# A change to a kernel

A Trainium2 kernel in raw Bass. Each change is traced through the code before it is run; then its result is given, and at the end why.

## The inputs

From the reference program:

~~~python
kernel_name = 'mk_adaln_d2_jaxref_r8_f3e6c4'
~~~

The reference program's inputs, by name, type and shape:

~~~text
L0_attn_x: float32 [1, 2048, 256]
L0_attn_Wq: float32 [256, 256]
L0_attn_Wk: float32 [256, 16]
L0_attn_Wv: float32 [256, 16]
L0_attn_Wo: float32 [256, 256]
L0_attn_bo: float32 [256]
L0_ffn_gate_weight: float32 [8, 256]
L0_ffn_wi: float32 [8, 256, 1024]
L0_ffn_wo: float32 [8, 1024, 256]
L0_c: float32 [1, 256]
L0_wmod: float32 [256, 1536]
L1_attn_W_in: float32 [256, 768]
L1_attn_b_in: float32 [768]
L1_attn_W_out: float32 [256, 256]
L1_attn_b_out: float32 [256]
L1_attn_gamma: float32 [256]
L1_attn_beta: float32 [256]
L1_ffn_gate_w: float32 [8, 256]
L1_ffn_w1: float32 [8, 512, 256]
L1_ffn_w2: float32 [8, 256, 512]
L1_ffn_w3: float32 [8, 512, 256]
L1_c: float32 [1, 256]
L1_wmod: float32 [256, 1536]
~~~

## The kernel

This version passes the check below. Parts that the changes do not touch are left out, as marked.

~~~python
import concourse.bass as bass
from concourse import mybir
from contextlib import ExitStack
FP = mybir.dt.float32
BF = mybir.dt.bfloat16
U32 = mybir.dt.uint32
ALU = mybir.AluOpType
ACT = mybir.ActivationFunctionType
AX = mybir.AxisListType
P = 128
T = 2048
D = 256
NT = T // P
KH = D // P
H, HD = 16, 16
GH = 4
NG = H // GH
QC = 512
NC = T // QC
TQ = QC // P
MODS = 6
SA, CA, GA, SB, CB, GB = range(MODS)
# ... lines 23 to 41 left out
    def step(ins):
        count[0] += 1
        ins.then_inc(sem, 1)
        eng.wait_ge(sem, count[0])
# ... lines 46 to 51 left out
        last = nc.vector.bn_stats(k.stats[:, i, :], k.x[:, i, :])
    step(last)
    for i in tiles:
        last = nc.vector.bn_aggr(k.mv[:, i, :], k.stats[:, i, :])
# ... lines 56 to 60 left out
    last = nc.vector.bn_stats(k.stats[:, i, :], k.x[:, i, :])
# ... lines 62 to 68 left out
def ln_rstd(nc, pool, k, q, var_ready, rstd_ready):
    pool.wait_ge(var_ready, q + 1)
    s = slice(TQ * q, TQ * (q + 1))
    nc.gpsimd.tensor_tensor(k.rstd[:, s], k.var[:, s], k.mhalf[:, s], ALU.pow).then_inc(rstd_ready, 1)
def ln_apply(nc, dve, step, k, q, scale, shift, rstd_ready, h_ready):
    if rstd_ready is not None:
        dve.wait_ge(rstd_ready, q + 1)
    for i in range(TQ * q, TQ * (q + 1)):
        last = nc.vector.tensor_scalar(k.h[:, i, :], k.x[:, i, :], k.mv[:, i, 0:1], k.rstd[:, i:i + 1],
                                       ALU.subtract, ALU.mult)
# ... lines 79 to 81 left out
    nc.vector.tensor_tensor(hq, hq, bcast(shift, TQ), ALU.add).then_inc(h_ready, 1)
def ln_bias(nc, dve, k, q, rstd_ready, bias_ready):
    if rstd_ready is not None:
        dve.wait_ge(rstd_ready, q + 1)
    s = slice(TQ * q, TQ * (q + 1))
    nc.vector.scalar_tensor_tensor(k.nbias[:, s], k.mv[:, s, 0], -1.0, k.rstd[:, s],
                                   ALU.mult, ALU.mult).then_inc(bias_ready, 1)
def ln_normal(nc, act, k, q, bias_ready, norm_ready):
    act.wait_ge(bias_ready, q + 1)
    for i in range(TQ * q, TQ * (q + 1)):
        last = nc.scalar.activation(k.h[:, i, :], k.x[:, i, :], ACT.Identity, bias=k.nbias[:, i:i + 1],
                                    scale=k.rstd[:, i:i + 1])
    last.then_inc(norm_ready, 1)
def normal_rows(nc, k, q, h_ready):
    for i in range(TQ * q, TQ * (q + 1)):
        last = nc.vector.tensor_scalar(k.h[:, i, :], k.x[:, i, :], k.mv[:, i, 0:1], k.rstd[:, i:i + 1],
                                       ALU.subtract, ALU.mult)
    last.then_inc(h_ready, 1)
def turned_modulated(nc, k, layer, half, out, src):
    return nc.scalar.activation(out, src, ACT.Identity, bias=k.modcol[:, layer, 0, half:half + 1],
                                scale=k.modcol[:, layer, 1, half:half + 1])
def turn_columns(nc, k, layer, bank):
    for n, row in enumerate((SB, CB)):
        for half in range(KH):
            at = P * (KH * n + half)
            last = nc.tensor.transpose(bank[:, at:at + P], k.mod[:, layer, row, P * half:P * (half + 1)], k.ident[:, :])
    return last
def column_of(bank):
    return bank.rearrange("p (n c) -> p n c", c=P)[:, :, 0]
def ln_modulate(nc, dve, step, k, q, scale, shift, norm_ready, h_ready):
    dve.wait_ge(norm_ready, q + 1)
    hq = quarter(k.h, q)
    step(nc.vector.tensor_tensor(hq, hq, bcast(scale, TQ), ALU.mult))
    nc.vector.tensor_tensor(hq, hq, bcast(shift, TQ), ALU.add).then_inc(h_ready, 1)
# ... lines 116 to 197 left out
def phase_front(nc, k, a, sem, sb):
# ... lines 199 to 206 left out
    ctx = ExitStack()
    with ctx:
# ... lines 209 to 218 left out
        modcol = sb("modcol", [P, 2, KH])
# ... lines 220 to 246 left out
        silu_done, col_done, col_ready, wk_ready = sem("f_silu_done"), sem("f_col_done"), sem("f_col_ready"), sem("f_wk_ready")
# ... lines 248 to 257 left out
        var2_ready, rstd2_ready = sem("f_var2_ready"), sem("f_rstd2_ready")
# ... lines 259 to 264 left out
        def _(pe):
# ... lines 266 to 292 left out
            def vals(r, c):
# ... lines 294 to 371 left out
            def values(u):
# ... lines 373 to 394 left out
            last.then_inc(col_done, 1)
# ... lines 396 to 400 left out
            pe.wait_ge(col_ready, 2)
# ... lines 402 to 442 left out
        def _(act):
# ... lines 444 to 448 left out
            def copy_turned(c):
                if c >= 2:
                    act.wait_ge(ring_done, at[("V", c - 2)] + 1)
                for half in range(KH):
                    act.wait_ge(tp_done, 2 * c + half + 1)
                    nc.scalar.activation(hT[:, c % 2, half, :], sc[0][:, half, :], ACT.Identity,
                                         bias=modcol[:, 0, half:half + 1], scale=modcol[:, 1, half:half + 1]).then_inc(hT_ready, 1)
            def piece(c, step, j):
                act.wait_ge(pj_done, 3 * min(c, BY_DVE) + 9 * max(0, c - BY_DVE) + 3 * step + j + 1)
                if j == 2:
                    nc.scalar.activation(ks[:, QC * c:QC * (c + 1)], pj[2], ACT.Identity, bias=kpart[:, 3:4],
                                         scale=kpart[:, 0:1]).then_inc(part_done, 1)
                else:
                    if c >= 2:
                        act.wait_ge(spilled[step], 16 * (c - 1))
                    nc.scalar.copy(parts[:, c % 2, step, j, :], pj[j]).then_inc(part_done, 1)
            def copy_mod(r, n):
                act.wait_ge(ring_done, r + 1)
                nc.scalar.copy(k.mod[:, 0, n, :], bank(r)[:, 0:D]).then_inc(ring_used[r % RING], 1)
# ... lines 468 to 477 left out
            def copy_out(s):
# ... lines 479 to 481 left out
                nc.scalar.copy(oT[c][:, g, :], ot[:, :]).then_inc(o_copied, 1)
# ... lines 483 to 486 left out
            act.wait_ge(col_ready, 2)
            act.wait_ge(const_in, 16 * 2)
            copy_turned(0)
            for c in range(NC):
# ... lines 491 to 494 left out
                if c < BY_DVE:
                    for j in range(2):
                        act.wait_ge(rest_done, 4 * c + j + 1)
                        nc.scalar.copy(parts[:, c % 2, 1, j, :], rest[:, j, :]).then_inc(part_done, 1)
                    for n in range(3, 5):
                        act.wait_ge(rest_done, 4 * c + n)
                        nc.scalar.activation(ks[:, QC * c:QC * (c + 1)], rest[:, 2, :], ACT.Identity, bias=kpart[:, 3:4],
                                             scale=kpart[:, 0:1]).then_inc(part_done, 1)
# ... lines 503 to 508 left out
            for u, (s, kt) in enumerate(units):
# ... lines 510 to 513 left out
                for pair in range(2):
                    h = place[("E", u, pair)]
                    act.wait_ge(s_done, h + 1)
                    nc.scalar.activation(prob[:, u % 2, 2 * pair:2 * pair + 2, off:QC], sc[h % 2][:, :, off:QC],
                                         ACT.Exp, scale=HD ** -0.5).then_inc(e_done, 1)
# ... lines 519 to 526 left out
        def _(dve):
# ... lines 528 to 557 left out
            def maxima(r, n):
# ... lines 559 to 568 left out
                if n + 1 == upto[s]:
# ... lines 570 to 574 left out
                    step(nc.vector.tensor_tensor(m2[:, 1, :, :], mneg[:, :, :], m2[:, 0, :, :], ALU.subtract))
# ... lines 576 to 598 left out
            def split(c):
                for j in range(2):
                    dve.wait_ge(part_done, pieces_before(c) + j + 1)
                    nc.vector.tensor_tensor(rest[:, j, :], pj[j], parts[:, c % 2, 0, j, :], ALU.subtract).then_inc(rest_done, 1)
# ... lines 603 to 605 left out
                for j in range(2):
                    dve.wait_ge(part_done, pieces_before(c) + 3 + j + 1)
                    nc.vector.tensor_tensor(parts[:, c % 2, 2, j, :], rest[:, j, :], parts[:, c % 2, 1, j, :],
                                            ALU.subtract).then_inc(low_done, 1)
# ... lines 610 to 616 left out
            dve.wait_ge(col_done, 1)
            nc.vector.tensor_copy(modcol[:, 0, :], ot[:, 0:KH]).then_inc(col_ready, 1)
            nc.vector.tensor_scalar_add(modcol[:, 1, :], ot[:, KH:2 * KH], 1.0).then_inc(col_ready, 1)
# ... lines 620 to 640 left out
            dve.wait_ge(rstd2_ready, NC)
        @block.sync
        def _(sp):
# ... lines 644 to 665 left out
            def load_queries(c, h0, h1, landed):
                for part in range(3):
                    sp.wait_ge(spilled[part], 16 * (c + 1))
                src = k.q_dram[c, :, :, :].rearrange("s (d h) n -> (s d) (h n)", d=HD)[:, QC * h0:QC * h1]
                dst = qs[:, c, :, :].rearrange("r h n -> r (h n)")[:, QC * h0:QC * h1]
                for row, count in ((0, 3 * HD), (3 * HD, 3 * HD), (6 * HD, HD)):
                    sp.dma_start(dst[row:row + count, :], src[0:count, :]).then_inc(landed, 16)
# ... lines 673 to 689 left out
        def _(pool):
# ... lines 691 to 715 left out
            def fold_gate():
# ... lines 717 to 719 left out
                for t in range(KH):
                    nc.gpsimd.tensor_tensor(wo[:, t, :], wo[:, t, :], k.mod[:, 0, GA, :], ALU.mult).then_inc(wo_ready, 1)
                nc.gpsimd.tensor_tensor(bo[:, :], bo[:, :], k.mod[:, 0, GA, :], ALU.mult).then_inc(done, 1)
# ... lines 723 to 728 left out
            def rstd2(n):
                c = done_order[n]
                pool.wait_ge(var2_ready, n + 1)
                s_ = slice(TQ * c, TQ * (c + 1))
                nc.gpsimd.tensor_tensor(k.rstd[:, s_], k.var[:, s_], k.mhalf[:, s_], ALU.pow).then_inc(rstd2_ready, 1)
            for u, (s, kt) in enumerate(units):
# ... lines 735 to 738 left out
                if u in rstd_after:
                    rstd2(rstd_after[u])
# ... lines 741 to 747 left out
            for n in range(len(rstd_after), NC):
                rstd2(n)
            pool.wait_ge(rstd2_ready, NC)
# ... lines 751 to 753 left out
MIX_LOADS = 8
HALVES = 6 * E
TURNED = [0, 1, 2, 3, 5, 4, 6, 7]
def raw_of(k, e):
    if e in (4, 7):
        return k.rot_t[:, :, :, :].rearrange("p i s n -> p (i s n)")[:, 0:3072]
    slot = {0: 4, 1: 5, 2: 6, 3: 7, 5: 4, 6: 7}[e]
    return k.flat1[:, 3072 * slot:3072 * (slot + 1)]
# ... lines 762 to 771 left out
def turn_half(nc, k, bank, n):
    raw, m, half = raw_of(k, TURNED[n // 6]), n // 2 % 3, n % 2
    for j in range(4):
        if m < 2:
            src = 1024 * m + D * j + P * half
        else:
            src = 2048 + F1 * (j % 2) + P * (2 * half + j // 2)
        last = nc.tensor.transpose(bank[:, P * j:P * (j + 1)], raw[:, src:src + P], k.ident[:, :])
    return last
BY_DVE0 = 6
IN_TAIL, AT_START, IN_SUMS, IN_MIX = 12, 24, 30, 36
# ... lines 783 to 786 left out
def load_mix(sp, k, a):
    def load(dst, src):
        sp.dma_start(dst, src).then_inc(k.mix_in, 16)
    load(k.w_in[:, :, :], a.L1_attn_W_in.rearrange("(t p) n -> p t n", p=P))
    load(k.b_kv[:, :], a.L1_attn_b_in[D:3 * D].partition_broadcast(P))
# ... lines 792 to 794 left out
    for dst, src in ((k.gamma, a.L1_attn_gamma), (k.beta, a.L1_attn_beta), (k.bq, a.L1_attn_b_in[0:D])):
        sp.dma_start(dst[:, :], src.rearrange("(t p) -> p t", p=P),
                     allow_slow_non_contiguous=True).then_inc(k.mix_in, 16)
# ... lines 798 to 806 left out
def phase_router0(nc, k, a, sem):
    NST = len(SLOT_TILES)
    ctx = ExitStack()
    with ctx:
        def sb(name, shape, dt=FP):
            return ctx.enter_context(nc.sbuf_tensor("r0_" + name, shape, dt))
        def psum(name, shape):
            return ctx.enter_context(nc.psum_tensor("r0_" + name, shape, FP))
# ... lines 815 to 827 left out
        chosen = sb("chosen", [P, NT, E], BF)
# ... lines 829 to 832 left out
        at_pos, at_blk = sb("at_pos", [P, NT, P], BF), sb("at_blk", [P, NT, NS0], BF)
        code = sb("code", [P, NT, 5, NS0], BF)
        w_part, w_left = sb("w_part", [P, 3, NT], BF), sb("w_left", [P, 2, NT])
        inv = sb("inv", [P, 5, E, NST])
        slot, taken, row = sb("slot", [P, E, NST]), sb("taken", [P, E, NST]), sb("row", [P, E, NST])
        wmod = k.flat1[:, 8192:11264].rearrange("p (t n) -> p t n", t=KH)
        gate_in, wmod_in, kept_x, kept_h = sem("r0_gate_in"), sem("r0_wmod_in"), sem("r0_kept_x"), sem("r0_kept_h")
        h_ready, gate_ready = sem("r0_h_ready"), sem("r0_gate_ready")
        col_done, col_ready = sem("r0_col_done"), sem("r0_col_ready")
# ... lines 842 to 847 left out
        block = ctx.enter_context(nc.Block())
        @block.sync
        def _(sp):
# ... lines 851 to 856 left out
            for q in range(NC):
                sp.wait_ge(h_ready, q + 1)
# ... lines 859 to 867 left out
        def _(pe):
# ... lines 869 to 882 left out
            def mod_rows(n):
                for t in range(KH):
                    last = nc.tensor.matmul(tp[n // 2][n % 2][:, :], k.mod[:, 1, GB, P * t:P * (t + 1)],
                                            wmod[:, t, QC * n:QC * (n + 1)], start=(t == 0), stop=(t == KH - 1))
                last.then_inc(rows_done, 1)
            turn_columns(nc, k, 0, plT).then_inc(col_done, 1)
            for q in range(NC):
                pe.wait_ge(h_ready, q + 1)
# ... lines 891 to 924 left out
        def _(act):
# ... lines 926 to 931 left out
            def copy_logits(q):
# ... lines 933 to 935 left out
                nc.scalar.copy(lT[0:64, q % 2, :], plT[0:64, :]).then_inc(lT_ready, 1)
            act.wait_ge(col_ready, 1)
# ... lines 938 to 944 left out
            for n in range(3):
                act.wait_ge(rows_done, n + 1)
                nc.scalar.copy(k.mod[:, 1, 2 * n:2 * n + 2, :].rearrange("p m d -> p (m d)"),
                               tp[n // 2][n % 2][:, :]).then_inc(mod_ready, 1)
        @block.vector
        def _(dve):
# ... lines 951 to 954 left out
            for q in range(NC):
                normal_rows(nc, k, q, h_ready)
                if q == 0:
                    dve.wait_ge(col_done, 1)
                    nc.vector.tensor_copy(k.modcol[:, 0, :, :].rearrange("p n t -> p (n t)"),
                                          column_of(plT[:, :])).then_inc(col_ready, 1)
# ... lines 961 to 971 left out
            tt(diff[:, :, :], logits[:, :, :], last_bcast(best[:, :], E), ALU.subtract).then_inc(diff_ready, 1)
# ... lines 973 to 980 left out
            step(tt(w_left[:, 0, :], weight[:, :], w_part[:, 0, :], ALU.subtract))
# ... lines 982 to 986 left out
            step(tt(tot[:, :, :], run[:, :, :], tot[:, :, :], ALU.subtract))
# ... lines 988 to 1000 left out
            for half in range(2):
                some = slice(NT // 2 * half, NT // 2 * (half + 1))
# ... lines 1003 to 1005 left out
            step(tt(w_left[:, 1, :], w_left[:, 0, :], w_part[:, 1, :], ALU.subtract))
# ... lines 1007 to 1016 left out
            step(stt(slot[:, :, :], inv[:, 1, :, :], float(P), inv[:, 0, :, :], ALU.mult, ALU.add))
            step(ts(row[:, :, :], slot[:, :, :], -1.0, 0.0, ALU.add, ALU.max))
            nc.vector.tensor_copy(k.tok0[:, :], row[:, :, :].rearrange("p e r -> p (e r)")).then_inc(tok_ready, 1)
            step(ts(taken[:, :, :], slot[:, :, :], 0.5, None, ALU.is_gt))
            step(ts(row[:, :, NST - 1], row[:, :, NST - 1], 2.0, upper[:, 0:1], ALU.mult, ALU.add))
            step(tt(row[:, :, :], row[:, :, :], iota_empty[:, :, :], ALU.subtract))
# ... lines 1023 to 1047 left out
def phase_experts0(nc, k, a, sem):
    NI = F0 // P
    RT = SLOT_TILES
    NST = len(RT)
    ctx = ExitStack()
    with ctx:
        pt = [ctx.enter_context(nc.psum_tensor(f"p5_t{t}", [P, QC], FP)) for t in range(KH)]
        ph = [ctx.enter_context(nc.psum_tensor(f"p5_h{s}", [P, QC], FP)) for s in range(2)]
        pw = [ctx.enter_context(nc.psum_tensor(f"p5_w{s}", [P, QC], FP)) for s in range(2)]
        ring = pt + ph + pw
        po = [ctx.enter_context(nc.psum_tensor(f"p5_o{s}", [P, D], FP)) for s in range(2)]
        wi, wo, rows = k.wi, k.wo_e, k.rows0
        gb2 = ctx.enter_context(nc.sbuf_tensor("gb2", [P, P], FP))
        gb_ready = sem("p5_gb_ready")
        gate_mag = ctx.enter_context(nc.sbuf_tensor("gate_mag", [P, 2, D], FP))
        gate_sgn = ctx.enter_context(nc.sbuf_tensor("gate_sgn", [P, 2, D], FP))
# ... lines 1064 to 1069 stand in the diff
        h_done = sem("p5_h_done")
        gelu_done = sem("p5_gelu_done")
        o_done = sem("p5_o_done")
        o_copied = sem("p5_o_copied")
        stored = [sem(f"p5_stored{s}") for s in range(2)]
        block = ctx.enter_context(nc.Block())
# ... lines 1076 to 1090 left out
        def _(pe):
# ... lines 1092 to 1132 left out
            for n in range(IN_TAIL):
# ... lines 1134 to 1139 left out
        def _(act):
            nc.scalar.activation(unread[:, :], k.rstd[:, 0:1], ACT.Gelu)
# ... lines 1142 to 1150 left out
            for n in range(0, IN_TAIL, 2):
                act.wait_ge(k.w_done, n + 1)
                nc.scalar.copy(half_of(k, n), ring[n % 6][:, :]).then_inc(k.w_act, 1)
        @block.vector
        def _(dve):
            for t in range(KH):
                rn = RT[2][1]
                nc.vector.tensor_copy(gb2[rn * t:rn * (t + 1), :],
                                      k.mod[rn * t:rn * (t + 1), 0, GB, P * t:P * (t + 1)]).then_inc(gb_ready, 1)
            dve.wait_ge(gb_ready, KH)
            step = stepper(dve, k.dve_step, k.dve_steps)
            m = k.mod[:, 1, :, :].rearrange("p (b m) d -> p b m d", b=2)
            gate = m[:, :, 2, :]
            step(nc.vector.tensor_scalar_add(m[:, :, 1, :], m[:, :, 1, :], 1.0))
            step(nc.vector.tensor_scalar(gate_sgn[:, :, :], gate, 0.0, 2.0, ALU.is_ge, ALU.mult))
# ... lines 1166 to 1173 stand in the diff
                    b = NST * e + r
                    dve.wait_ge(o_done, b + 1)
                    width, gate = (D, k.mod[:, 0, GB, :]) if rn == P else (P, gb2[:, :])
                    nc.vector.scalar_tensor_tensor(outr[:, s, r, 0:width], po[(3 * s + r) % 2][:, 0:width],
                                                   k.w0[:, b:b + 1], gate, ALU.mult, ALU.mult).then_inc(o_copied, 1)
            for n in range(1, IN_TAIL, 2):
# ... lines 1180 to 1198 left out
def phase_router1(nc, k, a, sem):
    ctx = ExitStack()
    with ctx:
        def sb(name, shape, dt=FP):
            return ctx.enter_context(nc.sbuf_tensor("r1_" + name, shape, dt))
        def psum(name, shape):
            return ctx.enter_context(nc.psum_tensor("r1_" + name, shape, FP))
# ... lines 1206 to 1217 left out
        cont, chosen = sb("cont", [P, E, NT]), sb("chosen", [P, NT, E], BF)
# ... lines 1219 to 1221 left out
        pick, slot = sb("pick", [P, 2, NT, E]), sb("slot", [P, 2 * NT])
        slot_i, blk_of, pos = sb("slot_i", [P, 2 * NT], mybir.dt.int32), sb("blk_of", [P, 2 * NT]), sb("pos", [P, 2 * NT])
        code_of = sb("code_of", [P, 2, NT, 2, NB], BF)
        cmp_b, blk_e = sb("cmp_b", [P, NB, E]), sb("blk_e", [P, NB])
        inv = sb("inv", [P, NB])
        gate_in, gate_ready, h_ready = sem("r1_gate_in"), sem("r1_gate_ready"), sem("r1_h_ready")
# ... lines 1228 to 1234 left out
        block = ctx.enter_context(nc.Block())
        @block.sync
        def _(sp):
# ... lines 1238 to 1242 left out
            sp.wait_ge(h_ready, 1)
# ... lines 1244 to 1248 left out
        def _(pe):
# ... lines 1250 to 1263 left out
            for q in range(NC):
                if q == NC - 1:
                    pe.wait_ge(h_ready, 1)
# ... lines 1267 to 1300 left out
        def _(act):
            def keep_half(n):
                act.wait_ge(k.w_done, n + 1)
                nc.scalar.copy(half_of(k, n), ring[n % 4][:, :]).then_inc(k.w_act, 1)
# ... lines 1305 to 1310 left out
            def copy_logits(q):
# ... lines 1312 to 1314 left out
                nc.scalar.copy(lT[0:64, q % 2, :], plT[0:64, :]).then_inc(lT_ready, 1)
# ... lines 1316 to 1322 left out
            for n in range(IN_MIX, HALVES):
                keep_half(n)
        @block.vector
        def _(dve):
# ... lines 1327 to 1330 left out
            normal_rows(nc, k, NC - 1, h_ready)
# ... lines 1332 to 1349 left out
            for j in range(2):
                last = tt(k.delta[:, j, :, :], lg[:, :, :], last_bcast(top[:, j, :], E), ALU.subtract)
# ... lines 1352 to 1358 left out
            step(tt(tot[:, :, :], run[:, :, :], tot[:, :, :], ALU.subtract))
# ... lines 1360 to 1367 left out
            step(tt(starts[:, :], ends[:, :], size[:, :], ALU.subtract))
# ... lines 1369 to 1373 left out
            step(nc.vector.reduce_sum(slot[:, :], pick[:, :, :, :].rearrange("p j i e -> p (j i) e"), AX.X))
            step(nc.vector.tensor_copy(slot_i[:, :], slot[:, :]))
            step(ts(slot_i[:, :], slot_i[:, :], 7, None, ALU.arith_shift_right))
            step(nc.vector.tensor_copy(blk_of[:, :], slot_i[:, :]))
            step(stt(pos[:, :], blk_of[:, :], -float(BLK), slot[:, :], ALU.mult, ALU.add))
# ... lines 1379 to 1410 left out
def phase_mix(nc, k, a, sem):
    ctx = ExitStack()
    with ctx:
        def sb(name, shape, dt=FP):
            return ctx.enter_context(nc.sbuf_tensor("m_" + name, shape, dt))
        def ps(name, shape):
            return ctx.enter_context(nc.psum_tensor("m_" + name, shape, FP))
        R2 = 2 * ROT
        tp = [ps(f"tp{t}", [P, QC]) for t in range(KH)]
        pk = [ps(f"k{s}", [P, D]) for s in range(2)]
        pv = [ps(f"v{s}", [P, QC]) for s in range(2)]
        pA, pw = ps("pA", [P, 4 * R2]), ps("pw", [P, QC])
        ring, ring2 = [pA, pw], [pw, pv[0], pv[1]]
        pwc, pbc, pAt = tp[0], tp[1][:, 0:D], tp[1][:, D:D + KH]
        xn = k.flat1[:, 12288:16384].rearrange("p (i d) -> p i d", i=NT)
        xnT = sb("xnT", [P, KH, T])
        w_in, w_out, b_kv, b_out, bq, rot_t = k.w_in, k.w_out, k.b_kv, k.b_out, k.bq, k.rot_t
        wqT = sb("wqT", [P, KH, D])
# ... lines 1429 to 1435 stand in the diff
        norm2 = sb("norm2", [P, NT, 2])
        inv_n = sb("inv_n", [P, NT, 2])
        w_tok = sb("w_tok", [P, NT, 32])
        prods = k.flat1[:, 16384:24576].rearrange("p (i s d) -> p i s d", i=NT, s=4)
# ... lines 1440 to 1444 left out
        mv2 = sb("mv2", [P, NT, 2])
        var2 = sb("var2", [P, NT])
        rstd2 = sb("rstd2", [P, NT])
        nbias2 = sb("nbias2", [P, NT])
        inner = Named()
        inner.x, inner.h, inner.stats, inner.mv = k.h, xn, k.stats, mv2
        inner.var, inner.rstd, inner.mhalf, inner.nbias = var2, rstd2, k.mhalf, nbias2
        x_in = k.x_in
        var_ready, rstd_ready = sem("m_var_ready"), sem("m_rstd_ready")
        var2_ready, rstd2_ready = sem("m_var2_ready"), sem("m_rstd2_ready")
# ... lines 1455 to 1465 stand in the diff
        prod_ready, norm_ready = sem("m_prod_ready"), sem("m_norm_ready")
        trig_ready, inv_ready, w_ready = sem("m_trig_ready"), sem("m_inv_ready"), sem("m_w_ready")
        tok_zero = sem("m_tok_zero")
        A_done, Arow_ready, A_ready = sem("m_A_done"), sem("m_Arow_ready"), sem("m_A_ready")
# ... lines 1470 to 1473 left out
        block = ctx.enter_context(nc.Block())
# ... lines 1475 to 1492 left out
        def _(pool):
            nc.gpsimd.memset(share[:, :], 1.0 / 64).then_inc(share_set, 1)
            pool.wait_ge(share_set, 1)
            nc.gpsimd.memset(share[64:P, :], 1.0 / 32).then_inc(share_set, 1)
            pool.wait_ge(share_set, 2)
            nc.gpsimd.memset(w_tok[:, :, :], 0.0).then_inc(tok_zero, 1)
            def outer(q):
                ln_rstd(nc, pool, k, q, var_ready, rstd_ready)
            def nested(q):
                ln_rstd(nc, pool, inner, q, var2_ready, rstd2_ready)
            def turn_products(i):
                pool.wait_ge(prod_ready, i + 1)
                nc.gpsimd.tensor_tensor(prods[:, i, 2:4, :], prods[:, i, 0::3, :], rot_t[:, i, :, :],
                                        ALU.mult).then_inc(trig_ready, 1)
            def token_weights(q):
                pool.wait_ge(norm_ready, 2 * TQ * (q + 1))
                s = slice(TQ * q, TQ * (q + 1))
                nc.gpsimd.tensor_tensor(inv_n[:, s, :].rearrange("p i s -> p (i s)"),
                                        norm2[:, s, :].rearrange("p i s -> p (i s)"),
                                        k.mhalf[:, 0:2 * TQ], ALU.pow).then_inc(inv_ready, 1)
# ... lines 1513 to 1531 stand in the diff
            def add_bias(q):
                nc.gpsimd.tensor_tensor(quarter(k.x, q), quarter(k.x, q), bcast(b_all[:, :], TQ),
                                        ALU.add).then_inc(sum_ready, 1)
            pool.wait_ge(gated, NC)
# ... lines 1536 to 1541 left out
                ln_rstd(nc, pool, k, q, var3_ready, rstd3_ready)
        @block.vector
        def _(dve):
            step = stepper(dve, k.dve_step, k.dve_steps)
            tt = nc.vector.tensor_tensor
# ... lines 1547 to 1569 stand in the diff
                tt(prods[:, i, 3, :].rearrange("p (n two) -> p n two", two=2), kp, vp[:, :, ::-1],
# ... lines 1571 to 1618 stand in the diff
            nc.vector.tensor_copy(A_mix[:, :], pA[:, D:D + R2])
            step(nc.vector.tensor_copy(A_sum[:, :], plain[:, :, 0]))
            tt(A_sum[:, :], A_sum[:, :], plain[:, :, 1], ALU.add)
            step(tt(A_mix[:, :], A_mix[:, :], pA[:, D + R2:2 * D], ALU.add))
            mixed = A_mix[:, :].rearrange("p (n two) -> p n two", two=2)
# ... lines 1624 to 1626 left out
            tt(out[:, :, 1], A_sum[:, :], A_dif[:, :], ALU.subtract).then_inc(Arow_ready, 1)
# ... lines 1628 to 1635 left out
            gate_rows(NC - 1)
            add_rows(NC - 1)
# ... lines 1638 to 1643 left out
            for i in range(NT):
# ... lines 1645 to 1652 left out
                tt(k.x[:, i, :], k.x[:, i, :], pk[i % 2][:, :], ALU.add).then_inc(y_used, 1)
                if i >= TQ and i % TQ == 2:
                    ln_bias(nc, dve, k, i // TQ - 1, rstd3_ready, bias3_ready)
# ... lines 1656 to 1659 left out
            ln_tile_stats(nc, dve, step, k, NT - 1, var3_ready)
            dve.wait_ge(rstd3_ready, NC)
        @block.scalar
        def _(act):
            def keep_half(n):
# ... lines 1665 to 1708 stand in the diff
                squares(TQ * q + 2)
                if q + 2 < NC:
                    nested(q + 2)
                squares(TQ * q + 3)
            for n in range(AT_START, IN_SUMS):
                keep_half(n)
            act.wait_ge(A_ready, 1)
            act.wait_ge(wout_ready, 1)
            nc.scalar.activation(w_sc[:, 1, :], w_out[:, 1, :], ACT.Copy, scale=A[:, 1:2]).then_inc(wsc_ready, 1)
            for n in range(IN_SUMS, IN_MIX):
                keep_half(n)
            for q in range(NC - 1):
                ln_normal(nc, act, k, q, bias3_ready, normal3_ready)
        @block.tensor
        def _(pe):
            pe.wait_ge(weights_in, 16 * MIX_LOADS)
# ... lines 1725 to 1729 left out
            for n in range(IN_TAIL, AT_START):
                if n % 6 == 0:
                    pe.wait_ge(k.raw_in[n // 6], 48)
                if n >= IN_TAIL + 2:
# ... lines 1734 to 1740 stand in the diff
                    last.then_inc(tp_done, 1)
            def keys_values(i):
                pe.wait_ge(xnT_ready, 2 * (i // TQ) + 2)
                for out, n, used, done in ((pv, 2, vals_ready, v_done), (pk, 1, prod_ready, k_done)):
                    if i >= 2:
                        pe.wait_ge(used, i - 1)
                    nc.tensor.matmul(out[i % 2][:, 0:D], share[:, :], b_part[:, D * (n - 1):D * n], start=True, stop=False)
# ... lines 1748 to 1751 left out
            def sum_products(q):
                pe.wait_ge(trig_ready, TQ * (q + 1))
                pe.wait_ge(w_ready, q + 1)
                pe.wait_ge(k.w_act, AT_START - BY_DVE0)
                for j in range(TQ):
                    last = nc.tensor.matmul(pA[32 * j:32 * (j + 1), :], w_tok[:, TQ * q + j, :],
# ... lines 1758 to 1768 stand in the diff
                keys_values(TQ * q + 1)
                if q + 1 < NC:
                    turn(q + 1)
                keys_values(TQ * q + 2)
# ... lines 1773 to 1777 left out
            def turn_weights(n):
                if n % 6 == 0:
                    pe.wait_ge(k.raw_in[TURNED[n // 6]], 48)
                if n >= AT_START + 3:
                    pe.wait_ge(k.w_act, n - 2 - BY_DVE0)
                turn_half(nc, k, ring2[n % 3], n).then_inc(k.w_done, 1)
            pe.wait_ge(vals_ready, NT)
            for n in range(AT_START, IN_SUMS):
# ... lines 1786 to 1805 left out
            pe.wait_ge(prod_ready, NT)
            pe.wait_ge(norm_ready, 2 * NT)
            for i in range(NT):
                if i >= 2:
                    pe.wait_ge(y_used, i - 1)
                for t in range(KH):
                    last = nc.tensor.matmul(pk[i % 2][:, :], xnT[:, t, P * i:P * (i + 1)], w_c[:, t, :],
                                            start=(t == 0), stop=(t == KH - 1))
                last.then_inc(y_done, 1)
def phase_experts1(nc, k, a, sem, out):
    FT = F1 // P
    ctx = ExitStack()
    with ctx:
        px = ctx.enter_context(nc.psum_tensor("e1_x", [P, KH, P], FP))
        pg = [ctx.enter_context(nc.psum_tensor(f"e1_g{s}", [P, F1], FP)) for s in range(2)]
        pu = [ctx.enter_context(nc.psum_tensor(f"e1_u{s}", [P, F1], FP)) for s in range(2)]
        py = [ctx.enter_context(nc.psum_tensor(f"e1_y{s}", [P, D], FP)) for s in range(2)]
        pw = ctx.enter_context(nc.psum_tensor("e1_w", [P, 3, NB], FP))
        w_row = ctx.enter_context(nc.sbuf_tensor("w_row", [P, NB], FP))
        w_part = ctx.enter_context(nc.sbuf_tensor("w_part", [P, NB], FP))
# ... lines 1826 to 1828 left out
        def small(name, shape, dt=FP):
            return ctx.enter_context(nc.sbuf_tensor("e1_" + name, shape, dt))
# ... lines 1831 to 1834 left out
        w_hi = small("w_hi", [P, 3, 2 * NT], BF)
        wcode_ready = sem("e1_wcode_ready")
        xT = ctx.enter_context(nc.sbuf_tensor("xT1", [P, 2, KH, P], FP))
        g = ctx.enter_context(nc.sbuf_tensor("silu_g", [P, 2, F1], FP))
        m = ctx.enter_context(nc.sbuf_tensor("mid1", [P, 2, F1], FP))
# ... lines 1840 to 1842 left out
        y = ctx.enter_context(nc.sbuf_tensor("y1", [P, 2, D], FP))
# ... lines 1844 to 1854 left out
        block = ctx.enter_context(nc.Block())
# ... lines 1856 to 1920 left out
        def _(act):
# ... lines 1922 to 1932 left out
            def gate_weights(i, s):
                e = act.value_load(k.block_expert[0:1, bass.ds(2 * i + s, 1)], min_val=0, max_val=E - 1)
                nc.scalar.copy(wg[:, s, :], k.w1T[:, e, 0, :]).then_inc(wg_ready, 1)
# ... lines 1936 to 1953 left out
        def _(dve):
# ... lines 1955 to 1964 left out
            def copy_y(b):
# ... lines 1966 to 1969 left out
                nc.vector.scalar_tensor_tensor(y[:, s, :], py[s][:, :], w_row[:, b:b + 1], k.mod[:, 1, GB, :],
# ... lines 1971 to 1973 left out
            def rows_of_slots():
                step(ts(taken[:, :], k.slot1[:, :], 0.5, None, ALU.is_gt))
                step(stt(row[:, :], k.slot1[:, :], -1.0, k.iota_empty[:, :], ALU.add, ALU.subtract))
                step(tt(row[:, :], row[:, :], taken[:, :], ALU.mult))
                step(tt(k.row_of[:, :], row[:, :], k.iota_empty[:, :], ALU.add))
            def token_weights():
                step(stt(size[:, :, :], lg[:, :, :], -1.0, lg[:, :, :], ALU.mult, ALU.max))
                for j in range(2):
                    last = tt(f[:, j, :, :], size[:, :, :], last_bcast(top[:, j, :], E), ALU.max)
                step(last)
                step(ts(f[:, :, :, :], f[:, :, :, :], 0.02, None, ALU.mult))
                step(stt(f[:, :, :, :], delta[:, :, :, :], -1.0, f[:, :, :, :], ALU.mult, ALU.is_le))
                step(stt(f[:, 1, :, :], oh[:, 0, :, :], 0.5, f[:, 1, :, :], ALU.is_lt, ALU.mult))
                step(tt(ex[:, :, :, :], ex[:, :, :, :], f[:, :, :, :], ALU.mult))
                step(nc.vector.reduce_sum(den[:, :], ex[:, :, :, :].rearrange("p j i e -> p (j i) e"), AX.X))
                step(nc.vector.reciprocal(weight[:, :], den[:, :]))
                for n in range(3):
                    src = weight if n == 0 else w_rest[:, n - 1, :]
                    step(nc.vector.tensor_copy(w_hi[:, n, :], src[:, :]))
                    if n < 2:
                        step(tt(w_rest[:, n, :], src[:, :], w_hi[:, n, :], ALU.subtract))
# ... lines 1995 to 2007 left out
            token_weights()
# ... lines 2009 to 2077 left out
def build(nc, a, out, upto=99):
    ctx = ExitStack()
    with ctx:
        def sem(name):
            return ctx.enter_context(nc.semaphore(name))
# ... lines 2083 to 2086 left out
        def sbuf(stack, name, shape, dt=FP):
            return stack.enter_context(nc.sbuf_tensor("k_" + name, shape, dt))
        k = Named()
        k.sum0 = nc.dram_tensor("sum0", [T + E * CAP, D], FP).ap()
        k.h_rows = nc.dram_tensor("h_rows", [T, D], FP).ap()
        k.q_dram = nc.dram_tensor("q_dram", [NC, 3, D, QC], BF).ap()
        k.dve_step = sem("dve_step")
        k.dve_steps = [0]
        k.sum1 = nc.dram_tensor("sum1", [T + BLK, D], FP).ap()
        k.tok_of = sbuf(ctx, "tok_of", [P, NB], U32)
        k.row_of = sbuf(ctx, "row_of", [P, NB], U32)
        k.x = sbuf(ctx, "x", [P, NT, D])
        k.h = sbuf(ctx, "h", [P, NT, D])
        k.mod = sbuf(ctx, "mod", [P, 2, MODS, D])
        k.mv = sbuf(ctx, "mv", [P, NT, 2])
        k.var = sbuf(ctx, "var", [P, NT])
        k.rstd = sbuf(ctx, "rstd", [P, NT])
        k.mhalf = sbuf(ctx, "mhalf", [P, NT])
        k.modcol = sbuf(ctx, "modcol_b", [P, 2, 2, KH])
        k.block_expert = sbuf(ctx, "block_expert", [P, NB], U32)
        k.ident = sbuf(ctx, "ident", [P, P])
        k.ident_bf = sbuf(ctx, "ident_bf", [P, P], BF)
        k.maskq = sbuf(ctx, "maskq", [P, P], BF)
        k.before = sbuf(ctx, "before", [P, P], BF)
        k.ones_bf = sbuf(ctx, "ones_bf", [P, P], BF)
        k.nbias = sbuf(ctx, "nbias", [P, NT])
        k.stats = sbuf(ctx, "stats", [P, NT, 6])
        with ExitStack() as attn:
            phase_front(nc, k, a, early_sem, lambda name, shape, dt=FP: sbuf(attn, name, shape, dt))
        nc.clear_and_free_semaphores(early)
        nc.all_engine_barrier()
        k.w1T = sbuf(ctx, "w1T", [P, E, 3, 1024])
        k.flat1 = k.w1T[:, :, :, :].rearrange("p e m n -> p (e m n)")
        k.rot_t = sbuf(ctx, "rot_t", [P, NT, 2, 2 * ROT])
        k.x_in = [sem(f"x_in{q}") for q in range(NC)]
        k.kept_x1, k.kept_h1 = sem("kept_x1"), sem("kept_h1")
        k.raw_in = [sem(f"raw_in{e}") for e in range(E)]
        k.w_done, k.w_act, k.w_dve = sem("w_done"), sem("w_act"), sem("w_dve")
        mixer = ExitStack()
# ... lines 2126 to 2131 stand in the diff
        k.beta = sbuf(mixer, "beta", [P, KH])
        k.mix_in = sem("mix_in")
        experts0 = ExitStack()
        with experts0:
            k.wi = k.flat1[:, 0:4096].rearrange("p (s t n) -> p s t n", s=2, t=KH)
            k.wo_e = k.flat1[:, 4096:8192].rearrange("p (s t n) -> p s t n", s=2, t=F0 // P)
            k.w_in0 = [sem(f"w_in0_{s}") for s in range(2)]
            k.rows0 = sbuf(experts0, "rows0", [P, 2, len(SLOT_TILES), D])
            k.tok0, k.row0 = sbuf(experts0, "tok0", [P, NS0], U32), sbuf(experts0, "row0", [P, NS0], U32)
            k.w0 = sbuf(experts0, "w0", [P, NS0])
# ... lines 2142 to 2148 left out
        mixer.close()
        experts1 = ExitStack()
        with experts1:
            k.at_pos = sbuf(experts1, "at_pos", [P, 2, NT, BLK], BF)
            k.hT1 = sbuf(experts1, "hT1", [P, 2 * KH * QC])
            k.wcode = k.hT1[:, 0:NT * 3 * NB].bitcast(BF).rearrange("p (j i n b) -> p j i n b", j=2, i=NT, n=3)
            k.lg, k.top = sbuf(experts1, "lg", [P, NT, E]), sbuf(experts1, "top", [P, 2, NT])
            k.oh, k.delta = sbuf(experts1, "oh", [P, 2, NT, E]), sbuf(experts1, "delta", [P, 2, NT, E])
            k.ex = sbuf(experts1, "ex", [P, 2, NT, E])
            k.at_blk = sbuf(experts1, "at_blk", [P, 2, NT, NB], BF)
            k.slot1, k.iota_empty = sbuf(experts1, "slot1", [P, NB]), sbuf(experts1, "iota_empty", [P, NB])
            k.xb = sbuf(experts1, "xb", [P, 2, D])
# ... lines 2161 to 2186 left out
def kernel(**inputs):
# ... lines 2188 to 2197 left out
    out = nc.dram_tensor("out_0_dram", (1, T, D), FP, kind="ExternalOutput").ap()
# ... lines 2199 to 2201 left out
~~~

## The check

Each version is built for the chip and then run in the instruction-level simulator with its race detector on. The run must end, and the outputs must be finite and agree with the reference within bounds. A version can fail by a data race, a semaphore race, a deadlock, NaN or inf, wrong values, a read of memory that it has not written, or a refusal by the build. The simulator fills memory that was never written with NaN and refuses most reads of bytes that still belong to an earlier tile.

## Change 1, to the kernel above

~~~diff
--- before.py
+++ after.py
@@ -1064,6 +1064,7 @@
         rowsT = ctx.enter_context(nc.sbuf_tensor("rowsT0", [P, 2, KH, CAP], FP))
         mid = ctx.enter_context(nc.sbuf_tensor("mid0", [P, NI, CAP], FP))
         outr = ctx.enter_context(nc.sbuf_tensor("outr0", [P, 2, 3, D], FP))
+        b_rest = ctx.enter_context(nc.sbuf_tensor("b_rest0", [P, 2 * D], FP))
         unread = ctx.enter_context(nc.sbuf_tensor("unread0", [P, 1], FP))
         t_done = sem("p5_t_done")
         rowsT_ready = sem("p5_rowsT_ready")
@@ -1166,8 +1167,17 @@
             step(nc.vector.scalar_tensor_tensor(gate_mag[:, :, :], gate, -1.0, gate, ALU.mult, ALU.max))
             step(nc.vector.tensor_scalar_max(gate_mag[:, :, :], gate_mag[:, :, :], 0.25))
             step(nc.vector.scalar_tensor_tensor(gate, gate_sgn[:, :, :], -1.0, gate_mag[:, :, :], ALU.add, ALU.mult))
+            def bias_parts():
+                dve.wait_ge(k.mix_in, 16 * MIX_LOADS)
+                step(nc.vector.tensor_copy(k.b_part[:, :], k.b_kv[:, :]))
+                step(nc.vector.tensor_tensor(b_rest[64:P, :], k.b_kv[64:P, :], k.b_part[64:P, :], ALU.subtract))
+                step(nc.vector.tensor_copy(k.b_part[64:P, :], b_rest[64:P, :]))
+                step(nc.vector.tensor_tensor(b_rest[96:P, :], b_rest[96:P, :], k.b_part[96:P, :], ALU.subtract))
+                step(nc.vector.tensor_copy(k.b_part[96:P, :], b_rest[96:P, :]))
             for e in range(E):
                 s = e % 2
+                if e == 4:
+                    bias_parts()
                 if e >= 2:
                     dve.wait_ge(stored[s], 16 * NST * (e // 2))
                 for r, (r0, rn) in enumerate(RT):
@@ -1429,7 +1439,7 @@
         w_sc = sb("w_sc", [P, KH, D])
         w_c = sb("w_c", [P, KH, D])
         bq_rep = sb("bq_rep", [P, KH, P])
-        b_part, b_rest = sb("b_part", [P, 2 * D], BF), sb("b_rest", [P, 2 * D])
+        b_part = k.b_part
         share = sb("share", [P, P], BF)
         vals = sb("vals", [P, 2, D])
         sq = sb("sq", [P, 4, D])
@@ -1455,11 +1465,11 @@
         bias3_ready, normal3_ready = sem("m_bias3_ready"), sem("m_normal3_ready")
         col_done, col_ready = sem("m_col_done"), sem("m_col_ready")
         var3_ready, rstd3_ready = sem("m_var3_ready"), sem("m_rstd3_ready")
-        bias_ready, normal_x = sem("m_bias_ready"), sem("m_normal_x")
-        bias2_ready, normal_h = sem("m_bias2_ready"), sem("m_normal_h")
+        centred = sem("m_centred")
+        bias2_ready, normal_0, normal_h = sem("m_bias2_ready"), sem("m_normal_0"), sem("m_normal_h")
         h_ready = sem("m_h_ready")
         weights_in = k.mix_in
-        share_set, bpart_ready = sem("m_share_set"), sem("m_bpart_ready")
+        share_set = sem("m_share_set")
         q_done, wqT_ready = sem("m_q_done"), sem("m_wqT_ready")
         tp_done, xnT_ready = sem("m_tp_done"), sem("m_xnT_ready")
         k_done, v_done, vals_ready = sem("m_k_done"), sem("m_v_done"), sem("m_vals_ready")
@@ -1513,19 +1523,23 @@
                 pool.wait_ge(inv_ready, q + 1)
                 nc.gpsimd.tensor_tensor(w_tok[:, s, 0], inv_n[:, s, 0], inv_n[:, s, 1], ALU.mult).then_inc(w_ready, 1)
             outer(0)
+            nested(0)
             outer(1)
-            outer(2)
-            nested(0)
-            outer(3)
             nested(1)
             pool.wait_ge(weights_in, 16 * MIX_LOADS)
             pool.wait_ge(tok_zero, 1)
             turn_products(0)
-            nested(2)
+            outer(2)
             turn_products(1)
             turn_products(2)
+            nested(2)
+            turn_products(3)
+            token_weights(0)
+            outer(3)
+            turn_products(4)
+            turn_products(5)
             nested(3)
-            for i in range(3, NT):
+            for i in range(6, NT):
                 turn_products(i)
                 if i % TQ == TQ - 1:
                     token_weights(i // TQ)
@@ -1547,23 +1561,36 @@
             def stats(q):
                 dve.wait_ge(x_in[q], 16)
                 ln_stats(nc, dve, step, k, q, var_ready)
-            def outer_bias(q):
-                ln_bias(nc, dve, k, q, rstd_ready, bias_ready)
+            def centre(q):
+                for i in range(TQ * q, TQ * (q + 1)):
+                    last = nc.vector.scalar_tensor_tensor(k.h[:, i, :], k.x[:, i, :], k.mv[:, i, 0:1], k.mod[:, 1, CA, :],
+                                                          ALU.subtract, ALU.mult)
+                last.then_inc(centred, 1)
+            def spread(q):
+                dve.wait_ge(centred, q + 1)
+                dve.wait_ge(rstd_ready, q + 1)
+                for i in range(TQ * q, TQ * (q + 1)):
+                    last = nc.vector.scalar_tensor_tensor(k.h[:, i, :], k.h[:, i, :], k.rstd[:, i:i + 1], k.mod[:, 1, SA, :],
+                                                          ALU.mult, ALU.add)
+                last.then_inc(h_ready, 1)
+            def first_normal():
+                dve.wait_ge(rstd2_ready, 1)
+                for i in range(TQ):
+                    last = nc.vector.tensor_scalar(xn[:, i, :], k.h[:, i, :], mv2[:, i, 0:1], rstd2[:, i:i + 1],
+                                                   ALU.subtract, ALU.mult)
+                last.then_inc(normal_0, 1)
             def nested_bias(q):
-                ln_bias(nc, dve, inner, q, rstd2_ready, bias2_ready)
-            def modulate(q):
-                ln_modulate(nc, dve, step, k, q, k.mod[:, 1, CA, :], k.mod[:, 1, SA, :], normal_x, h_ready)
+                dve.wait_ge(rstd2_ready, q + 1)
+                s = slice(TQ * q, TQ * (q + 1))
+                nc.vector.scalar_tensor_tensor(nbias2[:, s], mv2[:, s, 0], -1.0, rstd2[:, s],
+                                               ALU.mult, ALU.mult).then_inc(bias2_ready, 1)
             def nested_stats(q):
                 dve.wait_ge(h_ready, q + 1)
                 ln_stats(nc, dve, step, inner, q, var2_ready)
             def products(i):
                 keys, values = pk[i % 2][:, :], vals[:, i % 2, :]
-                dve.wait_ge(v_done, i + 1)
-                if i >= 2:
-                    dve.wait_ge(norm_ready, 2 * (i - 1))
-                nc.vector.tensor_copy(values, pv[i % 2][:, 0:D]).then_inc(vals_ready, 1)
                 dve.wait_ge(vals_ready, i + 1)
-                dve.wait_ge(norm_ready, 2 * i + 1)
+                dve.wait_ge(norm_ready, 2 * i + 2)
                 tt(prods[:, i, 0:2, :].rearrange("p s d -> p (s d)"), keys, values, ALU.mult)
                 kp = keys[:, 0:R2].rearrange("p (n two) -> p n two", two=2)
                 vp = values[:, 0:R2].rearrange("p (n two) -> p n two", two=2)
@@ -1571,48 +1598,48 @@
                    ALU.mult).then_inc(prod_ready, 1)
             gate = k.mod[:, 1, GA, :]
             stats(0)
+            centre(0)
+            spread(0)
+            nested_stats(0)
             stats(1)
-            outer_bias(0)
-            dve.wait_ge(weights_in, 16 * MIX_LOADS)
+            first_normal()
+            centre(1)
+            spread(1)
+            nested_stats(1)
             nc.vector.memset(ones[:, :], 1.0)
-            step(nc.vector.tensor_copy(b_part[:, :], b_kv[:, :]))
-            step(tt(b_rest[64:P, :], b_kv[64:P, :], b_part[64:P, :], ALU.subtract))
-            step(nc.vector.tensor_copy(b_part[64:P, :], b_rest[64:P, :]))
-            step(tt(b_rest[96:P, :], b_rest[96:P, :], b_part[96:P, :], ALU.subtract))
-            nc.vector.tensor_copy(b_part[96:P, :], b_rest[96:P, :]).then_inc(bpart_ready, 1)
+            products(0)
+            nested_bias(1)
             stats(2)
-            outer_bias(1)
-            modulate(0)
-            outer_bias(2)
-            nested_stats(0)
+            products(1)
+            centre(2)
+            spread(2)
+            products(2)
+            nested_stats(2)
+            products(3)
+            nested_bias(2)
             stats(3)
-            nested_bias(0)
-            modulate(1)
-            outer_bias(3)
-            nested_stats(1)
-            modulate(2)
-            nested_bias(1)
-            products(0)
-            nested_stats(2)
-            products(1)
-            modulate(3)
-            nested_bias(2)
-            products(2)
+            products(4)
+            centre(3)
+            spread(3)
+            products(5)
             nested_stats(3)
-            products(3)
+            products(6)
             nested_bias(3)
             def gate_rows(q):
-                dve.wait_ge(normal_h, q + 1)
+                if q == 0:
+                    dve.wait_ge(normal_0, 1)
+                else:
+                    dve.wait_ge(normal_h, q)
                 tt(quarter(k.h, q), quarter(k.h, q), bcast(gate, TQ), ALU.mult).then_inc(gh_ready, 1)
             def add_rows(q):
                 dve.wait_ge(gh_ready, q + 1)
                 tt(quarter(k.x, q), quarter(k.x, q), quarter(k.h, q), ALU.add).then_inc(gated, 1)
-            for i in range(TQ, NT):
+            for i in range(7, NT):
                 products(i)
-                if i in (5, 8, 11):
-                    gate_rows(i // 3 - 1)
-                if i in (6, 9, 12):
-                    add_rows(i // 3 - 2)
+                if i in (7, 9, 11):
+                    gate_rows((i - 7) // 2)
+                if i in (8, 10, 12):
+                    add_rows((i - 8) // 2)
             dve.wait_ge(A_done, 1)
             plain = pA[:, 0:R2].rearrange("p (n two) -> p n two", two=2)
             nc.vector.tensor_scalar(A_rows[:, R2:D], pA[:, R2:D], 2.0, None, ALU.mult)
@@ -1665,44 +1692,43 @@
                 act.wait_ge(k.w_done, n + 1)
                 bank = ring[n % 2] if n < AT_START else ring2[n % 3]
                 nc.scalar.copy(half_of(k, n), bank[:, :]).then_inc(k.w_act, 1)
-            def outer(q):
-                ln_normal(nc, act, k, q, bias_ready, normal_x)
             def nested(q):
-                ln_normal(nc, act, inner, q, bias2_ready, normal_h)
+                act.wait_ge(bias2_ready, q)
+                for i in range(TQ * q, TQ * (q + 1)):
+                    last = nc.scalar.activation(xn[:, i, :], k.h[:, i, :], ACT.Identity, bias=nbias2[:, i:i + 1],
+                                                scale=rstd2[:, i:i + 1])
+                last.then_inc(normal_h, 1)
             def turned(q):
                 for half in range(KH):
                     act.wait_ge(tp_done, 2 * q + half + 1)
                     nc.scalar.activation(xnT[:, half, QC * q:QC * (q + 1)], tp[half][:, :], ACT.Identity,
                                          bias=k.beta[:, half:half + 1], scale=k.gamma[:, half:half + 1]).then_inc(xnT_ready, 1)
             def squares(i):
-                for s in range(2):
-                    n = 2 * i + s
-                    if s == 0:
-                        act.wait_ge(k_done, i + 1)
-                    else:
-                        act.wait_ge(vals_ready, i + 1)
+                def square(n, src, slot):
                     if n >= 4:
                         act.wait_ge(norm_ready, n - 3)
-                    nc.scalar.activation(sq[:, n % 4, :], vals[:, i % 2, :] if s else pk[i % 2][:, :], ACT.Square,
-                                         accum_out=norm2[:, i, s:s + 1]).then_inc(norm_ready, 1)
+                    nc.scalar.activation(sq[:, n % 4, :], src, ACT.Square,
+                                         accum_out=norm2[:, i, slot:slot + 1]).then_inc(norm_ready, 1)
+                act.wait_ge(v_done, i + 1)
+                if i >= 2:
+                    act.wait_ge(prod_ready, i - 1)
+                nc.scalar.copy(vals[:, i % 2, :], pv[i % 2][:, 0:D]).then_inc(vals_ready, 1)
+                act.wait_ge(vals_ready, i + 1)
+                square(2 * i, vals[:, i % 2, :], 1)
+                act.wait_ge(k_done, i + 1)
+                square(2 * i + 1, pk[i % 2][:, :], 0)
             act.wait_ge(weights_in, 16 * MIX_LOADS)
             act.wait_ge(q_done, 1)
             nc.scalar.copy(wqT[:, :, :].rearrange("p t n -> p (t n)"), pwc[:, :]).then_inc(wqT_ready, 1)
-            for n in range(IN_TAIL, AT_START - 2):
-                keep_half(n)
-            outer(0)
-            outer(1)
-            outer(2)
-            for n in range(AT_START - 2, AT_START):
+            for n in range(IN_TAIL, AT_START):
                 keep_half(n)
             act.wait_ge(col_done, 1)
-            nc.scalar.copy(k.modcol[:, 1, :, :].rearrange("p n t -> p (n t)"), column_of(pv[0][:, :])).then_inc(col_ready, 1)
-            nested(0)
+            nc.scalar.copy(k.modcol[:, 1, :, :].rearrange("p n t -> p (n t)"), column_of(pv[1][:, :])).then_inc(col_ready, 1)
             turned(0)
-            outer(3)
-            nested(1)
             for q in range(NC):
                 squares(TQ * q)
+                if q == 0:
+                    nested(1)
                 squares(TQ * q + 1)
                 if q + 1 < NC:
                     turned(q + 1)
@@ -1734,7 +1760,10 @@
                     pe.wait_ge(k.w_act, n - 1 - BY_DVE0)
                 turn_half(nc, k, ring[n % 2], n).then_inc(k.w_done, 1)
             def turn(q):
-                pe.wait_ge(normal_h, q + 1)
+                if q == 0:
+                    pe.wait_ge(normal_0, 1)
+                else:
+                    pe.wait_ge(normal_h, q)
                 if q >= 1:
                     pe.wait_ge(xnT_ready, 2 * q)
                 for last in transpose_quarter(nc, k, xn, q, tp):
@@ -1758,11 +1787,10 @@
                                             prods[:, TQ * q + j, :, :].rearrange("p s d -> p (s d)"),
                                             start=(q == 0), stop=(q == NC - 1), tile_position=(0, 32 * j))
                 return last
-            turn_columns(nc, k, 1, pv[0]).then_inc(col_done, 1)
+            turn_columns(nc, k, 1, pv[1]).then_inc(col_done, 1)
             pe.wait_ge(wqT_ready, 1)
             turn(0)
             pe.wait_ge(col_ready, 1)
-            pe.wait_ge(bpart_ready, 1)
             pe.wait_ge(share_set, 2)
             for q in range(NC):
                 keys_values(TQ * q)
@@ -2126,6 +2154,7 @@
         k.w_in = sbuf(mixer, "w_in", [P, KH, 3 * D])
         k.w_out = sbuf(mixer, "w_out", [P, KH, D])
         k.b_kv = sbuf(mixer, "b_kv", [P, 2 * D])
+        k.b_part = sbuf(mixer, "b_part", [P, 2 * D], BF)
         k.b_out = sbuf(mixer, "b_out", [P, D])
         k.bq = sbuf(mixer, "bq", [P, KH])
         k.gamma = sbuf(mixer, "gamma", [P, KH])
~~~

### Trace

1. Hunks in order.
- Experts0 allocations: new `b_rest` [128, 512] FP32 (2048 bytes per partition).
- Experts0 vector: `bias_parts()` at `e == 4`, using `k.mix_in`, `k.b_kv`, `k.b_part`, `b_rest` and the stepper semaphore.
- Mix allocations: `b_part = k.b_part`; the local `b_part` and `b_rest` go.
- Mix semaphores: `bias_ready`, `normal_x`, `bpart_ready` go; `centred` and `normal_0` come.
- Mix pool: new order of `outer`, `nested`, `turn_products`, `token_weights`.
- Mix vector: `centre`, `spread`, `first_normal`, `nested_bias`; `products` loses the copy into `vals`; `gate_rows` and `add_rows` move.
- Mix scalar: `nested(q)` only for q >= 1; `squares` copies `pv` into `vals`, then squares values before keys; columns come from `pv[1]`.
- Mix tensor: `turn` waits on `normal_0` or `normal_h`; `turn_columns` goes to `pv[1]`; the `bpart_ready` wait goes.
- Build: `k.b_part` [128, 512] BF16, 1024 bytes.

2. Space in experts0. Base: x 16384, h 16384, mod 12288, small LN buffers and modcol 416, stats 384, identity and masks 1536, three block tables about 480: 47872. `w1T` 98304 and `rot_t` 16384 give 162560. Mixer: 6144 + 2048 + 2048 + 1024 + 1024 + 24 gives 174872. `rows0` 6144 and the three slot tables about 288 give 181304. `gb2` and the two gate buffers 4608 give 185912. With CAP taken as 320 (last tile 64 rows), `rowsT` 5120, `mid` 10240, `outr` 6144, `b_rest` 2048 and `unread` 4 give 209468. The Trainium skill's SBUF page gives about 208 KiB usable, 212992. It fits by about 3.5 KiB as far as the printed lines allow; CAP and a few constants are left out. Mix itself shrinks by 2048.

3. Who writes `k.b_part`? `bias_parts` first waits `k.mix_in` for 16 * 8 = 128, then copies all rows, subtracts rows 64:128, copies the remainder, and repeats for 96:128. Each instruction goes through `step`, so each in-place read follows its writer. The starts 64 and 96 match on both inputs of each subtract. The place where `load_mix` is called is left out, so the reachability of 128 cannot be closed here; the semaphore is created before experts0. The first reader is the tensor engine in the next phase. The last `step` means the vector engine has seen the final copy complete before it leaves its block.

4. First trips in mix on the vector queue: `stats(0)` raises `var_ready` to 1, `centre(0)` writes `k.h` and raises `centred` to 1. `spread(0)` waits `centred >= 1` and `rstd_ready >= 1`. The pool runs `outer(0)` on `var_ready >= 1`, so it proceeds. `h_ready` becomes 1, `nested_stats(0)` raises `var2_ready`, the pool's `nested(0)` raises `rstd2_ready` to 1, and `first_normal` passes after `stats(1)`. Result: (x - mean) * CA * rstd + SA, the same modulated value as before. `normal_0` is 1. Quarter 1 repeats this: `outer(1)`, `nested(1)` raise their semaphores to 2. No cycle there.

5. Does `first_normal` overwrite raw weights still being read? `xn` is flat 12288:16384. The tensor engine in mix turns n = 12..23, experts 2 and 3, slots 6 and 7, flat 18432:24576. They do not overlap. `prods[i]` reaches 18432 at i = 4, and `products(4)` needs `v_done`-derived counts from matmuls that follow all turns n < 24 in the tensor queue; the TensorE page says matmuls complete in program order. Closed.

6. `pv[1]` for the columns: `turn_columns` writes it, the scalar engine reads it after `col_done >= 1`, and the tensor engine waits `col_ready >= 1` before any `keys_values`. Closed. `tp[0]` held `pwc`; `turn(0)` still follows `wqT_ready`.

7. Banks of keys and values. `keys_values(i)` rewrites `pv[i % 2]` after `vals_ready >= i - 1`, which is now the scalar copy of i - 2, its only reader. It rewrites `pk[i % 2]` after `prod_ready >= i - 1`; `products(i - 2)` waited for `norm_ready >= 2 * i - 2`, hence after the key square. The vector read of `pk` also waits for `norm_ready >= 2 * i + 2`, so both engines do not read the bank at once. `vals` slot reuse waits `prod_ready >= i - 1`. Closed.

8. Now the scalar queue against the vector queue. Scalar order for q = 0 is `squares(0)`, `nested(1)`, `squares(1)`, `turned(1)`, `squares(2)`, `nested(2)`, `squares(3)`: the last three come from the printed `squares(TQ * q + 2)`, `if q + 2 < NC: nested(q + 2)`, `squares(TQ * q + 3)`. Vector order is `products(0)`, `nested_bias(1)`, `stats(2)`, `products(1)`, `centre(2)`, `spread(2)`, `products(2)`, `nested_stats(2)`, `products(3)`, `nested_bias(2)`.

9. Run q = 0. `squares(0)` raises `vals_ready` to 1 and `norm_ready` to 2, so `products(0)` runs. `nested_bias(1)` waits `rstd2_ready >= 2` and raises `bias2_ready` to 1, so scalar `nested(1)`, waiting for 1, runs and `normal_h` is 1. Tensor `turn(1)` waits `normal_h >= 1` and passes. The pool does `turn_products(0)`, then `outer(2)` on `var_ready >= 3`, so `spread(2)` passes. `squares(1)` and `squares(2)` bring `vals_ready` to 3 and `norm_ready` to 6; `products(1)` and `products(2)` run.

10. Next, can `nested(2)` be reached by its signal? It executes `act.wait_ge(bias2_ready, q)` with q = 2. The value is 1. The second increment is `nested_bias(2)`, placed after `products(3)` on the vector queue. `products(3)` executes `dve.wait_ge(vals_ready, i + 1)`, which is 4, and then `norm_ready >= 8`. `vals_ready` is 3. Its fourth increment is the scalar copy inside `squares(3)`, which stands after `nested(2)` on the scalar queue.

11. Is there another source? The printed increments of `bias2_ready` are in `nested_bias` only, and of `vals_ready` in `squares` only. The old copy in `products` that could raise `vals_ready` on the vector side is removed. The scalar loop body is printed without a gap between `turned(q + 1)` and `squares(TQ * q + 2)`. So scalar waits for vector and vector waits for scalar, with `bias2_ready` = 1 and `vals_ready` = 3.

12. Remaining places. At q = 1, `nested(3)` waits for 3 between `squares(6)` and `squares(7)`; `nested_bias(3)` follows `products(6)`, so that pairing is sound, unlike q = 0. The gates: `gate_rows(0..2)` at i = 7, 9, 11 need `normal_0` and `normal_h` 1, 2; `gate_rows(3)` needs 3, the total of three `nested` calls. Pool `token_weights(0)` needs `norm_ready >= 8`, behind the same stall.

13. Weighing. The cycle of steps 8 to 11 does not depend on timing. It is met in the first quarter of the mixer, before any output. The unclosed items (the place of `load_mix`, the exact space) are only possible faults, and no race was found ahead of the cycle. The forecast is a hang: the scalar engine in `nested(2)`, the vector engine in `products(3)`.

Verdict before the run: it deadlocks (chance of passing: 3 in 100).

### Result

The version deadlocked.

~~~text
DeadlockException: Deadlock detected!
simulate(): machine quiescent with 41 timeline(s) still parked — deadlock:
  core 0 I-12023: parked on SemWait { wait: SyncWait { sync_type: semaphore, id: 175, ant_name: Some("m_tp_done"), wait_mode: sem_ge_imm, wait_value: Some(8), wait_reg: None }, receive_overhead_ns: 0 }
  core 0 I-12078: parked on SemWait { wait: SyncWait { sync_type: semaphore, id: 180, ant_name: Some("m_prod_ready"), wait_mode: sem_ge_imm, wait_value: Some(4), wait_reg: None }, receive_overhead_ns: 35 }
  core 0 I-12261: parked on SemWait { wait: SyncWait { sync_type: semaphore, id: 179, ant_name: Some("m_vals_ready"), wait_mode: sem_ge_imm, wait_value: Some(4), wait_reg: None }, receive_overhead_ns: 11 }
[cut]
~~~

## Trying a fix

Steps 8 to 11 found it. `m_vals_ready` at 4 is `products(3)`; `m_prod_ready` at 4 fits `turn_products(3)`, past the pool's `nested(2)`; `m_tp_done` at 8 is likely a left-out line; the rest is cut. `nested_bias(2)` must precede `products(3)`; moving it keeps the scalar order.

~~~diff
--- before.py
+++ after.py
@@ -1616,6 +1616,6 @@
             products(2)
             nested_stats(2)
+            nested_bias(2)
             products(3)
-            nested_bias(2)
             stats(3)
             products(4)
~~~

`nested_bias(2)` needs `rstd2_ready` at 3. The pool gets there after `turn_products(2)` and `nested_stats(2)`, both now ahead of it, so `nested(2)` and then `squares(3)` proceed. `nested_bias(3)` after `products(6)` needs only `squares(6)`, which precedes `nested(3)`. Counts and space do not change. The risk is a later fault the stall hid: a race on `k.h` or `xn`, an order in left-out lines, or values. Chance of passing: 85 in 100.

The patched version passed the check.

The run confirms the cure; the patched version was not run on a chip. "`nested_bias(2)` must precede `products(3)`" holds only while scalar `nested(2)` stands before `squares(3)`. "needs only `squares(6)`" is false: `nested_bias(3)` also waits for `rstd2_ready` at 4. The place given for `m_tp_done` is a guess at left-out lines. No other printed place needs mending.

## Why change 1 failed

The deciding rule comes from the code: a wait cannot be met by an increment that stands behind it on a cycle of queues. Before the change, `nested_bias(2)` stood before `products(2)`, and the vector engine itself copied `pv` into `vals`. A chip would hang too (not run); the Trainium skill's debugging page names unsatisfiable semaphore waits as a cause of hangs.

The trace in hindsight. The forecast was right, and steps 8 to 11 decided it. Step 2 took CAP as 320 and rested on left-out constants; since the simulator ran, the build found space. Step 3 left open whether `mix_in` reaches 128; the stall inside the mixer, past `bias_parts`, settles that it does. Step 12's reading that `nested(3)` is sound where it stands is borne out: the patched version leaves that call between `squares(6)` and `squares(7)`, with `nested_bias(3)` after `products(6)`, and passes.

To carry over. When a copy moves to another engine and takes its semaphore increment along, walk both queues together for the first iterations, and check that no wait standing before the new increment needs a signal that the other queue issues only after consuming it.
